# A change to a kernel

A Trainium2 kernel in raw Bass. Each change is traced through the code before it is run; then its result is given, and at the end why.

## The inputs

The reference program's inputs, by name, type and shape:

~~~text
x: float32 [128, 64, 128]
ctx_768: float32 [128, 64, 96]
g_xattn: float32 [2]
g_ffn: float32 [2]
L0_xattn_Wq: float32 [128, 512]
L0_xattn_Wk: float32 [96, 512]
L0_xattn_Wv: float32 [96, 512]
L0_xattn_Wo: float32 [512, 128]
L0_xattn_bo: float32 [128]
L0_ffn_gate_query: float32 [16, 128]
L0_ffn_log_temp: float32 []
L0_ffn_w1: float32 [16, 128, 512]
L0_ffn_b1: float32 [16, 512]
L0_ffn_w2: float32 [16, 512, 128]
L0_ffn_b2: float32 [16, 128]
L1_xattn_Wq: float32 [128, 1024]
L1_xattn_Wk: float32 [96, 1024]
L1_xattn_Wv: float32 [96, 1024]
L1_xattn_Wo: float32 [1024, 128]
L1_xattn_bo: float32 [128]
L1_ffn_Wr: float32 [128, 8]
L1_ffn_br: float32 [8]
L1_ffn_W1: float32 [8, 128, 128]
L1_ffn_b1: float32 [8, 128]
L1_ffn_W2: float32 [8, 128, 128]
L1_ffn_b2: float32 [8, 128]
~~~

## The kernel

This version passes the check below. Parts that the changes do not touch are left out, as marked.

~~~python
from contextlib import ExitStack
import concourse.bass as bass
from concourse import mybir
F32 = mybir.dt.float32
F16 = mybir.dt.float16
U32 = mybir.dt.uint32
I32 = mybir.dt.int32
ALU = mybir.AluOpType
ACT = mybir.ActivationFunctionType
AX = mybir.AxisListType
P = 128
B, N, D, DC = 128, 64, 128, 96
NT = B * N // P
DH = 64
NE, CAP, DFF = 16, 32, 512
FT = DFF // P
ITERS = 6
NE1, TOPK = 8, 2
EPS = 1e-5
class Step:
    def __init__(self, reg, mult, off):
        self.reg, self.mult, self.off = reg, mult, off
# ... lines 23 to 26 left out
    def div(self, g):
        return Step(self.reg, self.mult // g, self.off // g)
    def mod(self, m):
        assert self.reg is None or self.mult % m == 0
        return self.off % m
    def inside(self, n):
        return True if self.reg is not None else 0 <= self.off < n
    def upto(self, n):
        return self if self.reg is not None or self.off <= n else Step(None, 0, n)
    def times(self, k, add=0):
# ... lines 37 to 45 left out
def wait(eng, sem, step, per=1, add=0):
    if isinstance(sem, Counter):
        sem, add = sem.handle, add + sem.start
    if step.reg is None and step.times(per, per + add) <= 0:
        return
    eng.wait_ge(sem, step.times(per, per + add))
def pipeline(eng, body, first, last, lo, hi, unroll):
    a = -(-lo // unroll) * unroll
    n = max(0, (hi - a) // unroll)
    b = a + n * unroll
    for j in range(first, a):
        body(Step(None, 0, j))
    if n:
        with eng.Fori(0, n) as i:
            for u in range(unroll):
                body(Step(i, unroll, a + u))
    for j in range(b, last):
        body(Step(None, 0, j))
# ... lines 64 to 66 left out
def _build(nc, whole, I, out):
    made = {}
    def sb(ctx, name, shape, dt):
        made[name] = made.get(name, 0) + 1
        return ctx.enter_context(nc.sbuf_tensor(f"{name}_{made[name]}", shape, dt))
    def ps(ctx, name, shape, dt):
        made[name] = made.get(name, 0) + 1
        return ctx.enter_context(nc.psum_tensor(f"{name}_{made[name]}", shape, dt))
# ... lines 75 to 96 left out
    eps_col = sb(whole, "eps_col", [P, 1], F32)
# ... lines 98 to 101 left out
    stats = sb(whole, "stats", [P, NT, 6], F32)
    mean = sb(whole, "mean", [P, NT], F32)
    rstd = sb(whole, "rstd", [P, NT], F32)
    xv = I["x"].rearrange("b n d -> (b n) d").rearrange("(t p) d -> p t d", p=P)
    cv = I["ctx_768"].rearrange("b n d -> (b n) d").rearrange("(t p) d -> p t d", p=P)
# ... lines 107 to 112 left out
    def queue_stats(e, t):
        return e.bn_stats(tile_of(t, stats), tile_of(t, x))
    S0 = Sems("init")
    with nc.Block() as block:
        @block.scalar
        def _(e):
            n = load_all(e, S0["gates"], [(gates[:, 0:2], I["g_xattn"].partition_broadcast(P)),
                                        (gates[:, 2:4], I["g_ffn"].partition_broadcast(P))])
            e.wait_ge(S0["gates"], n)
            e.wait_ge(S0["zero"], 1)
            e.activation(tanh_g[:], gates[:], ACT.Tanh, bias=zero_col[:]).then_inc(S0["tanh"], 1)
            e.wait_ge(S0["tanh"], 1)
            e.activation(half_g[:], tanh_g[:, 3:4], ACT.Copy, scale=1.0 / TOPK)
        @block.vector
        def _(e):
            e.memset(zero_col[:], 0.0).then_inc(S0["zero"], 1)
            e.memset(eps_col[:], EPS)
            for q in range(4):
                e.memset(block_of_p[32 * q:32 * q + 32, :], float(N * (q % 2)))
            e.wait_ge(S0["iota"], 1)
            e.tensor_scalar(token_of_p[64:P, :], token_of_p[64:P, :], -float(N), None, ALU.add)
        @block.gpsimd
        def _(e):
            e.memset(ident16[:], 0.0).then_inc(S0["id"], 1)
            e.memset(ident32[:], 0.0).then_inc(S0["id"], 1)
            e.wait_ge(S0["id"], 2)
            for m in (ident16, ident32):
                e.affine_select(out=m[:], in_=m[:], compare_op=ALU.not_equal, fill=1.0, base=0,
                                pattern=[[-1, P]], channel_multiplier=1)
            e.iota(token_of_p[:], [[0, 1]], base=0, channel_multiplier=1,
                   allow_small_or_imprecise_dtypes=True).then_inc(S0["iota"], 1)
            e.iota(iota[:], [[1, P]], base=0, channel_multiplier=0,
                   allow_small_or_imprecise_dtypes=True)
    def split(e_act, e_dve, s, k, raw, hi, lo):
        if e_act is not None:
            e_act.activation(hi, raw, ACT.Copy).then_inc(s["w_hi"], 1)
        if e_dve is not None:
            e_dve.wait_ge(s["w_hi"], k + 1)
            e_dve.tensor_tensor(lo, raw, hi, ALU.subtract).then_inc(s["w_lo"], 1)
    def products(pairs):
        (lh, ll), (rh, rl) = pairs
        return [(lh, rh), (lh, rl), (ll, rh)]
    def matmul3(e, to, left, right, start=True, stop=True, **flags):
        three = products((left, right))
# ... lines 157 to 200 stand in the diff
        def half(hp):
            return slice(64 * hp, 64 * hp + 64)
        def tensor(e):
            e.wait_ge(s["w"], 16 * 5)
# ... lines 205 to 228 left out
        def parts(g, hl):
# ... lines 230 to 232 left out
        def scalar(e):
            for g in range(G):
# ... lines 235 to 237 left out
                e.activation(wqT[:], psW[:, 0], ACT.Copy).then_inc(s["wT_scalar"], 1)
                e.activation(wkT[:], psW[:, 1, :, 0:DC], ACT.Copy).then_inc(s["wT_scalar"], 1)
                for n, (frm, to) in enumerate(parts(g, 0)):
                    e.wait_ge(s["fold"], 2 * g + n + 1)
                    e.activation(to, frm, ACT.Copy).then_inc(s["fold_hi"], 1)
        def vector(e):
            for g in range(G):
# ... lines 245 to 247 left out
                e.tensor_copy(wvT[:], psW[:, 2, :, 0:DC]).then_inc(s["wT_vector"], 1)
                for n, ((frm, to), (_, hi)) in enumerate(zip(parts(g, 1), parts(g, 0))):
                    e.wait_ge(s["fold_hi"], 2 * g + n + 1)
                    e.tensor_tensor(to, frm, hi, ALU.subtract).then_inc(s["fold_lo"], 1)
        return tensor, scalar, vector
    def attention(tag, G, Wq, Wk, Wv, Wo, bo, gate, ew=None):
        first = ew is not None
        U = NT * G
        INNER = 512 * G
        s = Sems(tag)
        with ExitStack() as c:
            AT = sb(c, "AT", [DC, 2, G, 8, D], F16)
# ... lines 260 to 265 stand in the diff
                w1v = I["L0_ffn_w1"].rearrange("e d f -> d e f")
                w2v = I["L0_ffn_w2"].rearrange("e (k p) d -> p e k d", p=P)
                def load_w1(e, n):
                    e.dma_start(rawe[:, 0], w1v[:, bass.ds(n.value, 1), :].rearrange("d e f -> d (e f)"))\
                     .then_inc(s["ew1"], 16)
                def load_w2(e, n):
                    e.dma_start(rawe[:, 1].rearrange("p (k d) -> p k d", d=D),
# ... lines 273 to 279 stand in the diff
                wvT = sb(cw, "wvT", [P, 4, DC], F32)
                psW = ps(cw, "psW", [P, 3, 4, P], F32)
                psA = ps(cw, "psA", [P, 2, 512], F32)
                psB = ps(cw, "psB", [P, 2, 512], F32)
                if first:
                    raw_b2 = sb(cw, "raw_b2", [64, NE * D], F32)
                    hi_b2 = sb(cw, "hi_b2", [64, NE * D], F16)
                raw_o = raw[:, 3, :].rearrange("p (k d) -> p k d", d=D)
                weights = [(raw[:, 0, :], Wq), (raw[0:DC, 1, :], Wk), (raw[0:DC, 2, :], Wv),
                           (raw_o, Wo.rearrange("(k p) d -> p k d", p=P))]
                fold_tensor, fold_scalar, fold_vector = fold_weights(
                    s, G, (raw[:, 0, :], raw[0:DC, 1, :], raw[0:DC, 2, :], raw_o),
                    wqT, wkT, wvT, AT, Bw, psW, psA, psB)
                with nc.Block() as block:
                    @block.sync
# ... lines 295 to 353 stand in the diff
            vB = sb(c, "vB", [P, 2, 2, 2, 4, D], F16)
            E = sb(c, "E", [P, 2, 8, N], F32)
            Ph = sb(c, "Ph", [P, 2, 2, 4, P], F16)
            PT = sb(c, "PT", [P, 2, 2, 4, P], F16)
# ... lines 358 to 363 left out
            psV = ps(c, "psV", [P, 2, 512], F32)
# ... lines 365 to 369 left out
            psC = psXC[0:DC, P:2 * P].bitcast(F16).rearrange("p (k t) -> p k t", k=2)
            def half(hp):
                return slice(64 * hp, 64 * hp + 64)
            class Unit:
                def __init__(self, j, k):
                    self.j = j - k
                    self.on = self.j.inside(U)
# ... lines 377 to 385 stand in the diff
                    def body(j):
# ... lines 387 to 397 stand in the diff
                        if not a.opens:
                            return
# ... lines 400 to 417 stand in the diff
                        a, a1, a2, a3 = (Unit(j, k) for k in range(4))
                        def values(a, b, name):
# ... lines 420 to 426 stand in the diff
                        def keys(a, b):
                            wait(e, s[f"uc{b}"], a.j - 1)
# ... lines 429 to 435 stand in the diff
                            wait(e, s["ct" if first else "xt"], a.t - 1)
                            e.transpose(psX, xn[:, a.tp, :], ident32[:]).then_inc(s["X"], 1)
                        if a2.on:
                            values(a2, 1, "b")
                        if first and a.on:
# ... lines 441 to 445 left out
                        if a3.on:
# ... lines 447 to 451 left out
                            for n, (pl, vl) in enumerate(((0, 0), (0, 1), (1, 0))):
                                for pair in range(4):
                                    for b in range(2):
                                        last = e.matmul(psY[half(b), 0:D], PT[:, a3.par, pl, pair, half(b)],
# ... lines 456 to 458 left out
                            last.then_inc(s["PV"], 1)
                        if a.on:
                            if a.opens:
# ... lines 462 to 468 stand in the diff
                            values(a1, 0, "a")
                        if a2.on:
                            wait(e, s["plo"], a2.j)
# ... lines 472 to 489 left out
                def _(e):
                    def body(j):
                        a, a1, a2 = (Unit(j, k) for k in range(3))
                        def value_hi(a, b, name):
                            wait(e, s["V" + name], a.j)
                            wait(e, s["PV"], a.j - 2)
                            e.activation(vB[:, a.par, 0, b].rearrange("p k d -> p (k d)"), psV[:, b, :],
                                         ACT.Copy).then_inc(s["vh" + name], 1)
                        if first and a.on:
                            wait(e, s["C"], a.t - 2)
                            e.activation(cc[:, a.tp, 0, :], tile_of(a.t, ctx32), ACT.Copy).then_inc(s["chi"], 1)
                        if a.opens:
                            wait(e, s["X"], a.t - 2)
                            e.activation(xn[:, a.tp, :], tile_of(a.t, x), ACT.Identity, bias=column_of(a.t, nmr),
                                         scale=column_of(a.t, rstd)).then_inc(s["ln"], 1)
                        if a2.on:
                            value_hi(a2, 0, "a")
                        if a.opens:
                            wait(e, s["X"], a.t)
                            wait(e, s["S"], a.j - G - 1)
                            e.activation(xT[:, a.tp, :], psX, ACT.Copy).then_inc(s["xt"], 1)
                        if a2.on:
                            wait(e, s["mul"], a2.j)
                            wait(e, s["T"], a2.j - 2)
                            e.activation(Ph[:, a2.par, 0].rearrange("p k t -> p (k t)"),
                                         E[:, a2.par].rearrange("p h l -> p (h l)"), ACT.Copy)\
# ... lines 516 to 524 stand in the diff
                            wait(e, s["sub"], a1.j)
                            e.activation(E[:, a1.par], E[:, a1.par], ACT.Exp, bias=zero_col[:], scale=DH ** -0.5)\
                             .then_inc(s["exp"], 1)
                        if a.on:
                            wait(e, s["S"], a.j - 2)
                            for b in range(2):
# ... lines 531 to 537 stand in the diff
                        a, a1, a2 = (Unit(j, k) for k in range(3))
                        if first and a.on:
                            wait(e, s["chi"], a.t)
                            e.tensor_tensor(cc[:, a.tp, 1, :], tile_of(a.t, ctx32), cc[:, a.tp, 0, :], ALU.subtract)\
# ... lines 542 to 548 left out
                        if a.opens:
                            wait(e, s["ln"], a.t)
                            e.tensor_tensor(tile_of(a.t, x), tile_of(a.t, x), bo_rep[:], ALU.add).then_inc(s["bo"], 1)
# ... lines 552 to 556 left out
                        if first and a.on:
                            turn = a.j.mod(4)
                            n = (a.j - turn).div(4)
                            w = ew.w1 if turn < 2 else ew.w2.rearrange("p h e k d -> p h e (k d)")
                            hi, lo = (w[:, hl, bass.ds(n.value, 1), :].rearrange("p e f -> p (e f)") for hl in range(2))
                            if turn % 2 == 0:
                                wait(e, s["ew1" if turn == 0 else "ew2"], n, 16)
                                e.tensor_copy(hi, rawe[:, turn // 2]).then_inc(s["ew_hi"], 1)
                            else:
                                wait(e, s["ew_hi"], n, 2, turn // 2 - 1)
                                e.tensor_tensor(lo, rawe[:, turn // 2], hi, ALU.subtract).then_inc(s["ew_lo"], 1)
# ... lines 568 to 574 stand in the diff
                            e.tensor_tensor(vB[:, a.par, 1, b].rearrange("p k d -> p (k d)"), psV[:, b, :],
                                            vB[:, a.par, 0, b].rearrange("p k d -> p (k d)"), ALU.subtract)\
                             .then_inc(s["vl" + name], 1)
                        if a1.on:
                            wait(e, s["exp"], a1.j)
                            wait(e, s["mul"], a1.j - 2)
                            e.tensor_reduce(den[:, a1.par, :], E[:, a1.par], AX.X, ALU.add).then_inc(s["den"], 1)
                            wait(e, s["den"], a1.j)
                            e.reciprocal(rden[:, a1.par, :], den[:, a1.par, :]).then_inc(s["rden"], 1)
# ... lines 584 to 588 left out
                        if a.on:
# ... lines 590 to 593 left out
                            e.tensor_tensor(E[:, a.par], psS[:], top[:].unsqueeze(2).broadcast_to([P, 8, N]),
                                            ALU.subtract).then_inc(s["sub"], 1)
                        if a3.closes:
                            wait(e, s["res"], a3.t)
                            queue_stats(e, a3.t)
                        if a1.on:
                            value_lo(a1, 0, "a")
                        if a2.closes:
                            wait(e, s["PV"], a2.j)
# ... lines 603 to 609 stand in the diff
            self.w1 = sb(c, "ew1", [P, 2, NE, DFF], F16)
            self.w2 = sb(c, "ew2", [P, 2, NE, FT, D], F16)
            self.b1T = sb(c, "eb1T", [P, NE * FT], F32)
            self.b2 = sb(c, "eb2", [64, NE, D], F16)
            self.gq = sb(c, "gq32", [NE, D], F32)
            self.temp = sb(c, "temp", [P, 3], F32)
    def expert_choice(tag, gate, ew):
# ... lines 617 to 622 left out
    def select_tokens(tag, ew, idx16, gate_slot, tok_slot):
        s = Sems(tag)
        temp = ew.temp
        with ExitStack() as c:
            lg = sb(c, "lg", [P, NE, N], F32)
            rs = sb(c, "rs", [P, N], F32)
            lg_dram = nc.dram_tensor("gate_logits", [B, NE, N], F32).ap()
            rs_dram = nc.dram_tensor("token_scale", [NT, P], F32).ap()
# ... lines 631 to 637 stand in the diff
                gq = sb(cl, "gq", [P, 2, 32], F16)
                xh = sb(cl, "xh", [P, 2, 2, LT, D], F16)
                xT = sb(cl, "xTs", [P, 2, 2, LT, P], F16)
                L = sb(cl, "L", [P, 2, P], F32)
                psX = ps(cl, "psXs", [P, 2, 2, LT, P], F16)
                psL = ps(cl, "psL", [P, 2, 512], F32)
                psG = ps(cl, "psG", [P, 512], F32)
                with nc.Block() as block:
                    @block.sync
                    def _(e):
                        e.wait_ge(s["rsT"], 1)
                        e.dma_start(rs_dram, rsT[:]).then_inc(s["rs_out"], 16)
                        e.wait_ge(s["rs_out"], 16)
                        e.dma_start(rs[:], rs_dram.rearrange("t (b n) -> (t b) n", n=N)).then_inc(s["rs"], 16)
                        for j in range(STEPS):
                            e.wait_ge(s["l"], j + 1)
                            for k in range(LT):
                                t = LT * j + k
                                e.dma_start(lg_dram[2 * t:2 * t + 2].rearrange("b e n -> e b n"),
                                            L[32 * k:32 * k + NE, j % 2, :].rearrange("e (b n) -> e b n", n=N))\
                                 .then_inc(s[f"lg_out{j % 2}"], 16)
                        for par in range(2):
                            e.wait_ge(s[f"lg_out{par}"], 16 * LT * STEPS // 2)
                        e.dma_start(lg[:], lg_dram).then_inc(s["lg"], 16)
                        e.wait_ge(s["lg"], 16)
                        e.wait_ge(s["rs"], 16)
                    @block.tensor
                    def _(e):
# ... lines 666 to 677 left out
                        for j in range(STEPS):
# ... lines 679 to 688 left out
                            if j == 2:
                                e.wait_ge(s["rstd"], 1)
                                e.wait_ge(s["gq_lo"], 1)
                                e.transpose(psG[0:NT, P:2 * P], rstd[:], ident32[:]).then_inc(s["rT"], 1)
# ... lines 693 to 696 left out
                    def _(e):
                        def hi(j):
                            if j >= 2:
                                e.wait_ge(s["X"], j - 1)
                            e.activation(xh[:, j % 2, 0], x[:, LT * j:LT * j + LT, :], ACT.Copy).then_inc(s["x_hi"], 1)
                        def out(j):
                            e.wait_ge(s["L"], j + 1)
                            if j >= 2:
# ... lines 705 to 711 stand in the diff
                        e.activation(temp[:, 1:2], temp[:, 0:1], ACT.Exp, bias=zero_col[:], scale=-1.0).then_inc(s["rt"], 1)
                        for j in range(STEPS):
                            if j + 2 < STEPS:
                                hi(j + 2)
                            if j == 2:
                                e.wait_ge(s["rT"], 1)
                                e.activation(rsT[:], psG[0:NT, P:2 * P], ACT.Copy).then_inc(s["rsT"], 1)
                            out(j)
                    @block.gpsimd
                    def _(e):
                        for j in range(STEPS):
                            e.wait_ge(s["x_hi"], j + 1)
                            e.tensor_tensor(xh[:, j % 2, 1], x[:, LT * j:LT * j + LT, :], xh[:, j % 2, 0], ALU.subtract)\
                             .then_inc(s["x_lo"], 1)
                    @block.vector
                    def _(e):
                        e.memset(gq[:], 0.0).then_inc(s["gq_zero"], 1)
                        e.wait_ge(s["gq_zero"], 1)
                        e.tensor_reduce(gsum[:, 0:1], ew.gq[:], AX.X, ALU.add).then_inc(s["gsum"], 1)
                        e.wait_ge(s["gsum"], 1)
# ... lines 732 to 740 stand in the diff
                                e.wait_ge(s["L"], j - 1)
                            e.tensor_copy(xT[:, j % 2], psX[:, j % 2]).then_inc(s["xT"], 1)
                        e.wait_ge(s["rs"], 16)
                        e.wait_ge(s["rt"], 1)
                        e.tensor_scalar(rs[:], rs[:], temp[:, 1:2], None, ALU.mult).then_inc(s["rs_t"], 1)
# ... lines 746 to 758 left out
            with nc.Block() as block:
# ... lines 760 to 770 left out
                def _(e):
                    for axis, halves in enumerate(views):
                        for hf, (tv, zv, mx, mb, tot, tb) in enumerate(halves):
                            e.wait_ge(s[f"z{axis}"], hf + 1)
                            e.activation(zv, zv, ACT.Exp, bias=zero_col[:]).then_inc(s[f"e{axis}"], 1)
                        if axis == 0:
                            for hf, (tv, zv, mx, mb, tot, tb) in enumerate(halves):
                                e.wait_ge(s["s0"], hf + 1)
                                e.activation(tot, tot, ACT.Ln, bias=zero_col[:]).then_inc(s["l0"], 1)
                @block.vector
                def _(e):
                    for axis, halves in enumerate(views):
                        for tv, zv, mx, mb, tot, tb in halves:
                            e.tensor_reduce(mx, tv, AX.X, ALU.max).then_inc(s[f"m{axis}"], 1)
                        for hf, (tv, zv, mx, mb, tot, tb) in enumerate(halves):
                            e.wait_ge(s[f"m{axis}"], hf + 1)
                            e.tensor_tensor(zv, tv, mb, ALU.subtract).then_inc(s[f"z{axis}"], 1)
                        for hf, (tv, zv, mx, mb, tot, tb) in enumerate(halves):
                            e.wait_ge(s[f"e{axis}"], hf + 1)
                            e.tensor_reduce(tot, zv, AX.X, ALU.add).then_inc(s[f"s{axis}"], 1)
                        if axis == 0:
                            for hf, (tv, zv, mx, mb, tot, tb) in enumerate(halves):
                                e.wait_ge(s["l0"], hf + 1)
                                e.tensor_tensor(mx, mx, tot, ALU.add).then_inc(s["u0"], 1)
                            for hf, (tv, zv, mx, mb, tot, tb) in enumerate(halves):
                                e.wait_ge(s["u0"], hf + 1)
                                e.tensor_tensor(tv, tv, mb, ALU.subtract).then_inc(s["t0"], 1)
                            e.wait_ge(s["t0"], 2)
                        else:
                            for hf, (tv, zv, mx, mb, tot, tb) in enumerate(halves):
                                e.wait_ge(s["s1"], hf + 1)
                                e.reciprocal(tot, tot).then_inc(s["r1"], 1)
                            for hf, (tv, zv, mx, mb, tot, tb) in enumerate(halves):
                                e.wait_ge(s["r1"], hf + 1)
                                e.tensor_tensor(tv, zv, tb, ALU.mult).then_inc(s["p"], 1)
                            e.wait_ge(s["p"], 2)
                    for k in range(ITERS - 1):
                        for axis, halves in enumerate(views):
                            done = 4 * k + 2 * axis
                            for tv, zv, mx, mb, tot, tb in halves:
                                e.tensor_reduce(tot, tv, AX.X, ALU.add).then_inc(s["ps"], 1)
                            for hf, (tv, zv, mx, mb, tot, tb) in enumerate(halves):
                                e.wait_ge(s["ps"], done + hf + 1)
                                e.reciprocal(tot, tot).then_inc(s["pr"], 1)
                            for hf, (tv, zv, mx, mb, tot, tb) in enumerate(halves):
                                e.wait_ge(s["pr"], done + hf + 1)
                                e.tensor_tensor(tv, tv, tb, ALU.mult).then_inc(s["p"], 1)
# ... lines 818 to 844 left out
                def _(e):
                    for k in range(NE):
                        e.wait_ge(s["idx"], k // 4 + 1)
                        for q in range(4):
                            e.matmul(psG[32 * q:32 * q + 32, k, :], vals[:, k, :], ident32[:, q::4],
                                     start=True, stop=True)
                            last = e.matmul(psI[32 * q:32 * q + 32, k, :], idx32[:, k, :], ident32[:, q::4],
                                            start=True, stop=True)
                    last.then_inc(s["slots"], 1)
        s.close()
    def run_experts(tag, gate, ew, idx16, gate_slot, tok_slot):
        s = Sems(tag)
        w1, w2, b1T, b2 = ew.w1, ew.w2, ew.b1T, ew.b2
# ... lines 858 to 863 left out
        with ExitStack() as c:
# ... lines 865 to 881 left out
                def _(e):
                    for n in seeded.values():
                        e.sem_inc(n.handle, n.start)
                @block.vector
                def _(e):
                    e.memset(ones[:], 1.0)
            def flat(G, per, i, mult, off):
                reg = 0 if isinstance(G, int) else G * per
                if isinstance(G, int):
                    off += G * per
                if i is not None:
                    reg = reg + i * mult
# ... lines 894 to 936 left out
            with nc.Block() as block:
                @block.tensor
                def _(e):
# ... lines 940 to 957 left out
                    def body(a):
# ... lines 959 to 1016 left out
                def _(e):
                    for k in range(GT + 1):
# ... lines 1019 to 1021 left out
                        e.activation(xn[:, k % 2, 0], xnf[:, k % 2], ACT.Copy).then_inc(s["x_hi"], 1)
# ... lines 1023 to 1028 left out
                    def body(a):
                        j, par = a.j, a.par
                        def others():
                            if a.has(-1):
                                wait(e, s["gated"], j - 1)
                                wait(e, seeded["A"], j - 2)
                                e.activation(eo[:, 0], eo32[:], ACT.Copy).then_inc(s["eo_hi"], 1)
# ... lines 1036 to 1044 left out
                        for ft in range(FT):
                            if ft == 2:
                                others()
                            if a.has(1):
# ... lines 1049 to 1051 left out
                                e.activation(g32[:, ft, :], psH[:, ft, :], ACT.Gelu_apprx_tanh,
                                             bias=b1T[:, bass.ds(a.expert(1) * FT + ft, 1)]).then_inc(s["gelu"], 1)
# ... lines 1054 to 1060 left out
                def _(e):
# ... lines 1062 to 1090 left out
                    def body(a):
# ... lines 1092 to 1127 left out
                    def residual(G):
                        wait(e, seeded["A"], At(G, NE - 1).j)
                        for q in range(2):
                            xs = x[:].rearrange("p (t h) d -> p t h d", h=2)[:, bass.ds(G * RT, RT), q, :]
                            last = e.scalar_tensor_tensor(xs, psA[:, q], gate, xs, ALU.mult, ALU.add)
# ... lines 1133 to 1138 left out
    def routed(tag, so):
        norm_statistics(tag + "n")
        s = Sems(tag)
        with ExitStack() as c:
# ... lines 1143 to 1147 left out
            with ExitStack() as cr:
# ... lines 1149 to 1153 left out
                x0 = sb(cr, "x0", [P, D], F32)
# ... lines 1155 to 1169 left out
                psC = ps(cr, "psC", [P, 512], F32)
                psB = ps(cr, "psB", [P, 512], F32)
                dram = nc.dram_tensor("choices", [B, TOPK], U32)
                with nc.Block() as block:
                    @block.sync
                    def _(e):
                        load_all(e, s["w"], [(raw[:, 0], I["L1_ffn_W1"].rearrange("e d f -> d e f")),
                                             (raw[:, 1], I["L1_ffn_W2"].rearrange("e d f -> d e f"))])
                        load_all(e, s["c"], [(wr32[:], I["L1_ffn_Wr"]), (br[:], I["L1_ffn_br"].partition_broadcast(P)),
                                             (b12[:, 0], I["L1_ffn_b1"]), (b12[:, 1], I["L1_ffn_b2"])])
                        load_all(e, s["x0"], [(x0[bp::2, :], x[64 * bp:64 * bp + 1, :, :]) for bp in range(2)])
                        e.wait_ge(s["at"], 1)
                        e.dma_start(dram.ap(), at[:]).then_inc(s["choices"], 16)
                        e.wait_ge(s["choices"], 16)
                        e.dma_start(erow[:], dram.ap().rearrange("b k -> (b k)").unsqueeze(0)).then_inc(s["erow"], 16)
                        e.wait_ge(s["erow"], 16)
                    @block.gpsimd
                    def _(e):
                        e.iota(i8[:], [[1, NE1]], base=0, channel_multiplier=0,
                               allow_small_or_imprecise_dtypes=True).then_inc(s["i8"], 1)
                    parts = [(wr32[:], wr[:, 0], wr[:, 1]), (xn0[:], xh0[:, 0], xh0[:, 1]),
                             (raw[:, 0], w1[:, 0], w1[:, 1]), (raw[:, 1], w2[:, 0], w2[:, 1])]
                    @block.scalar
                    def _(e):
                        e.wait_ge(s["var"], 1)
                        e.activation(sd[:, 0:1], mv[:, 1:2], ACT.Sqrt, bias=eps_col[:]).then_inc(s["sd"], 1)
                        e.wait_ge(s["c"], 64)
                        split(e, None, s, 0, *parts[0])
                        e.wait_ge(s["ln0"], 1)
                        split(e, None, s, 1, *parts[1])
                        e.wait_ge(s["w"], 32)
                        split(e, None, s, 2, *parts[2])
                        split(e, None, s, 3, *parts[3])
# ... lines 1203 to 1259 left out
            TS = 2
# ... lines 1261 to 1274 left out
            with nc.Block() as block:
                @block.tensor
                def _(e):
# ... lines 1278 to 1282 left out
                    def body(j):
# ... lines 1284 to 1323 left out
                def _(e):
                    def body(j):
                        if (j - 1).inside(STEPS):
                            par = (j - 1).mod(2)
                            wait(e, s["bias"], j - 1)
                            wait(e, s["h_lo"], j - 2)
                            e.activation(g32[:], a32[:], ACT.Gelu, bias=zero_col[:]).then_inc(s["gelu"], 1)
                            wait(e, s["gelu"], j - 1)
                            wait(e, s["O"], j - 3)
                            e.activation(h[:, par, 0], g32[:], ACT.Copy).then_inc(s["h_hi"], 1)
                        if (j + 3).inside(STEPS):
                            par = (j + 3).mod(2)
                            wait(e, s["ln"], j + 3)
                            wait(e, s["X"], j + 1)
                            e.activation(xn[:, par, 0], xnf[:, par], ACT.Copy).then_inc(s["x_hi"], 1)
                    pipeline(e, body, -3, STEPS + 1, 6, STEPS - 4, 2)
                @block.vector
                def _(e):
                    def body(j):
# ... lines 1343 to 1362 left out
                        if j.inside(STEPS):
                            wait(e, s["H"], j)
                            wait(e, s["gelu"], j - 1)
                            bias = b1s[:, bass.ds(j.times(2 * TS), 2 * TS), :].rearrange("p b k -> p (b k)")
# ... lines 1367 to 1384 left out
                def _(e):
                    for k in range(0, NT, 8):
                        e.wait_ge(s["res"], (k + 8) // TS)
                        e.dma_start(ov[:, k:k + 8, :], x[:, k:k + 8, :]).then_inc(so, 16)
                    e.wait_ge(so, 16 * NT // 8)
        s.close()
    S0.close()
    with ExitStack() as c:
        ew = ExpertWeights(c)
# ... lines 1394 to 1418 left out
~~~

## The check

Each version is built for the chip and then run in the instruction-level simulator with its race detector on. The run must end, and the outputs must be finite and agree with the reference within bounds. A version can fail by a data race, a semaphore race, a deadlock, NaN or inf, wrong values, a read of memory that it has not written, or a refusal by the build. The simulator fills memory that was never written with NaN and refuses most reads of bytes that still belong to an earlier tile. The race detector takes semaphore waits and drains, with what follows from them, as order. Queue order serves between TensorE's matmuls and transposes, except in the row-tile case below; on another engine it does not order a compute instruction's write after an earlier compute instruction's read, whatever the distance. It also counts as data races, when nothing orders them, two engines on one PSUM bank and 32-partition quadrant, reads included; two matmuls from different row tiles of one tiling mode into one bank and quadrant; and two Pool instructions in which different Q7 cores both read or both write the same 16 partitions, the cores being counted from each operand's start partition. A wait on an engine's compute instruction covers its earlier compute instructions. Most reads of SBUF or PSUM bytes last written under another tensor's name are refused, padding included.

## Change 1, to the kernel above

~~~diff
--- before.py
+++ after.py
@@ -157,44 +157,45 @@
         for n, (a, b) in enumerate(three):
             last = e.matmul(to, a, b, start=start and n == 0, stop=stop and n == 2, **flags)
         return last
-    def queue_norm_vector(e, s, lnt):
-        me, mo = stats[:, :, 1], stats[:, :, 4]
-        e.tensor_tensor(lnt[:, 0, :], me, mo, ALU.subtract).then_inc(s["v"], 1)
-        e.tensor_tensor(lnt[:, 1, :], stats[:, :, 2], stats[:, :, 5], ALU.add).then_inc(s["v"], 1)
-        e.tensor_tensor(lnt[:, 2, :], me, mo, ALU.add).then_inc(s["v"], 1)
-        e.wait_ge(s["v"], 3)
-        e.tensor_scalar(mean[:], lnt[:, 2, :], 0.5, None, ALU.mult)
-        e.scalar_tensor_tensor(lnt[:, 0, :], lnt[:, 0, :], D / 4.0, lnt[:, 0, :],
-                               ALU.mult, ALU.mult).then_inc(s["v"], 1)
-        e.wait_ge(s["v"], 4)
-        e.tensor_tensor(lnt[:, 1, :], lnt[:, 1, :], lnt[:, 0, :], ALU.add).then_inc(s["v"], 1)
-        e.wait_ge(s["sqrt"], 1)
-        e.reciprocal(rstd[:], lnt[:, 2, :]).then_inc(s["rstd"], 1)
-    def queue_norm_scalar(e, s, lnt):
-        e.wait_ge(s["v"], 5)
-        e.activation(lnt[:, 2, :], lnt[:, 1, :], ACT.Sqrt, bias=eps_col[:], scale=1.0 / D).then_inc(s["sqrt"], 1)
-    def load_x(e, s):
-        for c in range(0, NT, 16):
-            e.dma_start(x[:, c:c + 16, :], xv[:, c:c + 16, :]).then_inc(s[f"x{c}"], 16)
-    def queue_first_stats(e, s):
-        for c in range(0, NT, 16):
-            e.wait_ge(s[f"x{c}"], 16)
-            with e.Fori(0, 2) as i:
-                for u in range(8):
-                    last = queue_stats(e, Step(i, 8, c + u))
-                    last.then_inc(s["stats"], 1)
-        e.wait_ge(s["stats"], NT)
+    def queue_norm(e, s, lnt, part, tiles):
+        me, mo = stats[:, tiles, 1], stats[:, tiles, 4]
+        a, b, v, y = (lnt[:, k, tiles] for k in range(4))
+        n = 16 * part
+        e.tensor_tensor(a, me, mo, ALU.subtract).then_inc(s["v"], 1)
+        e.tensor_tensor(b, stats[:, tiles, 2], stats[:, tiles, 5], ALU.add).then_inc(s["v"], 1)
+        e.tensor_tensor(v, me, mo, ALU.add).then_inc(s["v"], 1)
+        e.wait_ge(s["v"], n + 3)
+        e.tensor_scalar(mean[:, tiles], v, 0.5, None, ALU.mult).then_inc(s["v"], 1)
+        e.scalar_tensor_tensor(a, a, D / 4.0, a, ALU.mult, ALU.mult).then_inc(s["v"], 1)
+        e.wait_ge(s["v"], n + 5)
+        e.tensor_tensor(b, b, a, ALU.add).then_inc(s["v"], 1)
+        e.wait_ge(s["v"], n + 6)
+        e.tensor_scalar(v, b, 1.0 / D, EPS, ALU.mult, ALU.add).then_inc(s["v"], 1)
+        e.wait_ge(s["v"], n + 7)
+        e.tensor_scalar(y.bitcast(I32), v.bitcast(I32), -0.5, 1597463007.0, ALU.mult, ALU.add).then_inc(s["v"], 1)
+        for k in range(3):
+            e.wait_ge(s["v"], n + 8 + 3 * k)
+            e.scalar_tensor_tensor(a, y, -0.5, y, ALU.mult, ALU.mult).then_inc(s["v"], 1)
+            e.wait_ge(s["v"], n + 9 + 3 * k)
+            e.tensor_tensor(b, a, v, ALU.mult).then_inc(s["v"], 1)
+            e.wait_ge(s["v"], n + 10 + 3 * k)
+            if k < 2:
+                e.scalar_tensor_tensor(y, b, 1.5, y, ALU.add, ALU.mult).then_inc(s["v"], 1)
+        last = e.scalar_tensor_tensor(rstd[:, tiles], b, 1.5, y, ALU.add, ALU.mult)
+        return last
+    def queue_shift(e, s, part, tiles, nmr):
+        e.wait_ge(s["rstd"], part + 1)
+        e.scalar_tensor_tensor(nmr[:, tiles], mean[:, tiles], -1.0, rstd[:, tiles], ALU.mult, ALU.mult)\
+         .then_inc(s["nmr"], 1)
+    ALL = slice(0, NT)
     def norm_statistics(tag):
         s = Sems(tag)
         with ExitStack() as c:
-            lnt = sb(c, "lnt", [P, 3, NT], F32)
+            lnt = sb(c, "lnt", [P, 4, NT], F32)
             with nc.Block() as block:
                 @block.vector
                 def _(e):
-                    queue_norm_vector(e, s, lnt)
-                @block.scalar
-                def _(e):
-                    queue_norm_scalar(e, s, lnt)
+                    queue_norm(e, s, lnt, 0, ALL)
         s.close()
     def fold_weights(s, G, raw, wqT, wkT, wvT, AT, Bw, psW, psA, psB):
         raw_q, raw_k, raw_v, raw_o = raw
@@ -260,6 +261,7 @@
             Bw = sb(c, "Bw", [DC, 2, G, 2, 4, D], F16)
             bo_rep = sb(c, "bo_rep", [P, D], F32)
             nmr = sb(c, "nmr", [P, NT], F32)
+            lnt = sb(c, "lnt", [P, 4, NT], F32)
             if first:
                 ctx32 = sb(c, "ctx32", [P, NT, DC], F32)
                 rawe = sb(c, "rawe", [P, 2, DFF], F32)
@@ -273,7 +275,6 @@
                                 w2v[:, bass.ds(n.value, 1)].rearrange("p e k d -> p (e k) d"))\
                      .then_inc(s["ew2"], 16)
             with ExitStack() as cw:
-                lnt = sb(cw, "lnt", [P, 3, NT], F32)
                 raw = sb(cw, "raw", [P, 4, INNER], F32)
                 wqT = sb(cw, "wqT", [P, 4, P], F32)
                 wkT = sb(cw, "wkT", [P, 4, DC], F32)
@@ -295,59 +296,63 @@
                     def _(e):
                         load_all(e, s["w"], weights + [(bo_rep[:], bo.partition_broadcast(P))])
                         if first:
-                            load_x(e, s)
+                            def load_x(lo, hi):
+                                e.dma_start(x[:, lo:hi, :], xv[:, lo:hi, :]).then_inc(s[f"x{lo}"], 16)
+                            def load_c(lo, hi):
+                                e.dma_start(ctx32[:, lo:hi, :], cv[:, lo:hi, :]).then_inc(s[f"c{lo}"], 16)
+                            load_x(0, 8)
+                            load_c(0, 8)
+                            load_w1(e, Step(None, 0, 0))
+                            load_x(8, 16)
+                            load_w2(e, Step(None, 0, 0))
+                            load_c(8, 16)
+                            for t in range(16, NT, 16):
+                                load_x(t, t + 16)
+                                load_c(t, t + 16)
+                            e.dma_start(ew.gq[:], I["L0_ffn_gate_query"]).then_inc(s["gq"], 16)
+                            e.dma_start(ew.temp[:, 0:1], I["L0_ffn_log_temp"].partition_broadcast(P))\
+                             .then_inc(s["temp"], 16)
                             with nc.allow_non_contiguous_dma("a small bias, transposed once"):
                                 e.dma_start(ew.b1T[:], I["L0_ffn_b1"].rearrange("e (k p) -> p (e k)", p=P))\
                                  .then_inc(s["b1"], 16)
-                            e.dma_start(ew.gq[:], I["L0_ffn_gate_query"]).then_inc(s["gq"], 16)
-                            e.dma_start(ew.temp[:, 0:1], I["L0_ffn_log_temp"].partition_broadcast(P))\
-                             .then_inc(s["temp"], 16)
-                            e.wait_ge(s["b2_zero"], 2)
-                            for r in (0, 32):
-                                e.dma_start(raw_b2[r:r + 1, :], I["L0_ffn_b2"].rearrange("e d -> (e d)").unsqueeze(0))\
-                                 .then_inc(s["b2"], 16)
-                            for t in range(0, NT, 16):
-                                e.dma_start(ctx32[:, t:t + 16, :], cv[:, t:t + 16, :]).then_inc(s[f"c{t}"], 16)
-                            for t in range(0, NT, 16):
-                                e.wait_ge(s[f"c{t}"], 16)
-                            for name in ("b1", "gq", "temp"):
-                                e.wait_ge(s[name], 16)
                     @block.gpsimd
                     def _(e):
                         if first:
                             b2_flat = ew.b2[:].rearrange("p e d -> p (e d)")
-                            e.memset(raw_b2[:], 0.0).then_inc(s["b2_zero"], 1)
                             e.memset(b2_flat, 0.0).then_inc(s["b2_zero"], 1)
-                            e.wait_ge(s["b2_zero"], 2)
                             e.wait_ge(s["b2"], 32)
-                            e.tensor_copy(hi_b2[:], raw_b2[:]).then_inc(s["b2_hi"], 1)
-                            e.wait_ge(s["b2_hi"], 1)
-                            e.tensor_copy(b2_flat[0:1], hi_b2[0:1]).then_inc(s["b2_pair"], 1)
-                            e.wait_ge(s["b2_pair"], 1)
+                            e.wait_ge(s["b2_zero"], 1)
+                            e.tensor_copy(b2_flat[0:1], raw_b2[0:1]).then_inc(s["b2_hi"], 1)
+                            e.tensor_copy(hi_b2[32:33], raw_b2[32:33]).then_inc(s["b2_hi"], 1)
+                            e.wait_ge(s["b2_hi"], 2)
                             e.tensor_tensor(b2_flat[32:33], raw_b2[32:33], hi_b2[32:33], ALU.subtract)
                     @block.tensor
                     def _(e):
                         fold_tensor(e)
                     @block.scalar
                     def _(e):
-                        if not first:
-                            queue_norm_scalar(e, s, lnt)
+                        if first:
+                            for r in (0, 32):
+                                e.dma_start(raw_b2[r:r + 1, :], I["L0_ffn_b2"].rearrange("e d -> (e d)").unsqueeze(0))\
+                                 .then_inc(s["b2"], 16)
                         fold_scalar(e)
-                        if first:
-                            queue_norm_scalar(e, s, lnt)
                     @block.vector
                     def _(e):
-                        if not first:
-                            queue_norm_vector(e, s, lnt)
+                        if first:
+                            e.wait_ge(s["x0"], 16)
+                            for t in range(8):
+                                queue_stats(e, Step(None, 0, t)).then_inc(s["stats"], 1)
+                            e.wait_ge(s["stats"], 8)
+                            queue_norm(e, s, lnt, 0, slice(0, 8)).then_inc(s["rstd"], 1)
+                            queue_shift(e, s, 0, slice(0, 8), nmr)
+                        else:
+                            queue_norm(e, s, lnt, 0, ALL).then_inc(s["rstd"], 1)
+                            queue_shift(e, s, 0, ALL, nmr)
                         e.wait_ge(s["w"], 16 * 5)
                         e.tensor_scalar(bo_rep[:], bo_rep[:], gate, None, ALU.mult)
                         fold_vector(e)
-                        if first:
-                            queue_first_stats(e, s)
-                            queue_norm_vector(e, s, lnt)
-                        e.wait_ge(s["rstd"], 1)
-                        e.scalar_tensor_tensor(nmr[:], mean[:], -1.0, rstd[:], ALU.mult, ALU.mult)
-            cT = sb(c, "cT", [DC, 2, 2, P], F16)
+            RING = 4 if first else 2
+            cT = sb(c, "cT", [DC, RING, 2, P], F16)
             xn = sb(c, "xna", [P, 2, D], F32)
             xT = sb(c, "xTa", [P, 2, P], F32)
             u = sb(c, "u", [P, 2, 8, P], F32)
@@ -377,9 +382,10 @@
                     self.par = self.j.mod(2)
                     self.g = self.j.mod(2 * G) % G
                     self.t, self.tp = self.j.div(G), (self.j.mod(2 * G) // G) % 2
+                    self.ring = (self.j.mod(RING * G) // G) % RING
                     self.opens, self.closes = self.on and self.g == 0, self.on and self.g == G - 1
-            def ring(t, tp):
-                return (t - tp).div(2)
+            def ring(t, slot):
+                return (t - slot).div(RING)
             with nc.Block() as block:
                 @block.sync
                 def _(e):
@@ -387,11 +393,11 @@
                         a = Unit(j, 0)
                         if first and a.par == 0:
                             turn = a.j.mod(4)
-                            if turn == 0:
+                            if turn == 0 and (a.j.reg is not None or a.j.off > 0):
                                 n = a.j.div(4)
                                 wait(e, s["ew_lo"], n, 2, -2)
                                 load_w2(e, n)
-                            elif (a.j + 2).inside(U):
+                            elif turn == 2 and (a.j + 2).inside(U):
                                 n = (a.j - 2).div(4) + 1
                                 wait(e, s["ew_lo"], n, 2, -3)
                                 load_w1(e, n)
@@ -400,18 +406,18 @@
                         if first:
                             wait(e, s["ct"], a.t)
                             e.dma_start(context_T[bass.ds(a.t.value, 1)].rearrange("o p k -> p (o k)"),
-                                        cT[:, a.tp].rearrange("p h t -> p (h t)")).then_inc(s[f"stored{a.tp}"], 16)
+                                        cT[:, a.ring].rearrange("p h t -> p (h t)")).then_inc(s[f"stored{a.ring}"], 16)
                         else:
                             wait(e, s["Vb"], a.j - G - 1)
-                            e.dma_start(cT[:, a.tp].rearrange("p h t -> p (h t)"),
+                            e.dma_start(cT[:, a.ring].rearrange("p h t -> p (h t)"),
                                         context_T[bass.ds(a.t.value, 1)].rearrange("o p k -> p (o k)"))\
-                             .then_inc(s[f"ctx{a.tp}"], 16)
-                    if first:
-                        load_w1(e, Step(None, 0, 0))
+                             .then_inc(s[f"ctx{a.ring}"], 16)
                     pipeline(e, body, 0, U, 4, U - 4, 4)
                     if first:
-                        for tp in range(2):
-                            e.wait_ge(s[f"stored{tp}"], 16 * NT // 2)
+                        for slot in range(RING):
+                            e.wait_ge(s[f"stored{slot}"], 16 * NT // RING)
+                        for name in ("b1", "gq", "temp"):
+                            e.wait_ge(s[name], 16)
                 @block.tensor
                 def _(e):
                     def body(j):
@@ -420,7 +426,7 @@
                             wait(e, s["vl" + name], a.j - 1)
                             for n, (cl, bl) in enumerate(((0, 0), (0, 1), (1, 0))):
                                 for hp in range(2):
-                                    last = e.matmul(psV[half(hp), b, :], cT[:, a.tp, cl, half(b)],
+                                    last = e.matmul(psV[half(hp), b, :], cT[:, a.ring, cl, half(b)],
                                                     Bw[:, bl, a.g, hp].rearrange("p k d -> p (k d)"),
                                                     start=n == 0, stop=n == 2)
                             last.then_inc(s["V" + name], 1)
@@ -429,7 +435,7 @@
                             for h in range(4 * b, 4 * b + 4):
                                 last = matmul3(e, psU[:, b, P * (h % 4):P * (h % 4) + P],
                                                (AT[:, 0, a.g, h, :], AT[:, 1, a.g, h, :]),
-                                               (cT[:, a.tp, 0, :], cT[:, a.tp, 1, :]))
+                                               (cT[:, a.ring, 0, :], cT[:, a.ring, 1, :]))
                             last.then_inc(s[f"U{b}"], 1)
                         if a.opens:
                             wait(e, s["ln"], a.t)
@@ -462,7 +468,7 @@
                                 if first:
                                     wait(e, s["ct"], a.t)
                                 else:
-                                    wait(e, s[f"ctx{a.tp}"], ring(a.t, a.tp), 16)
+                                    wait(e, s[f"ctx{a.ring}"], ring(a.t, a.ring), 16)
                             keys(a, 0)
                             keys(a, 1)
                         if a1.on:
@@ -516,9 +522,9 @@
                              .then_inc(s["phi"], 1)
                         if first and a.on:
                             wait(e, s["C"], a.t)
-                            wait(e, s["Vb"], a.j - 2)
-                            wait(e, s[f"stored{a.tp}"], ring(a.t, a.tp) - 1, 16)
-                            e.activation(cT[:, a.tp], psC, ACT.Copy).then_inc(s["ct"], 1)
+                            wait(e, s["Vb"], a.j - RING)
+                            wait(e, s[f"stored{a.ring}"], ring(a.t, a.ring) - 1, 16)
+                            e.activation(cT[:, a.ring], psC, ACT.Copy).then_inc(s["ct"], 1)
                         if a2.on:
                             value_hi(a2, 1, "b")
                         if a1.on:
@@ -531,7 +537,14 @@
                                 wait(e, s[f"U{b}"], a.j)
                                 e.activation(u[:, a.par, 4 * b:4 * b + 4].rearrange("p h l -> p (h l)"),
                                              psU[:, b, :], ACT.Copy).then_inc(s[f"uc{b}"], 1)
-                    pipeline(e, body, 0, U + 2, 4, U, 4)
+                    if first:
+                        parts = (0, 8, 16, 32, 48, U)
+                        for part, (lo, hi) in enumerate(zip(parts, parts[1:])):
+                            e.wait_ge(s["nmr"], part + 1)
+                            e.wait_ge(s[f"c{lo}"], 16)
+                            pipeline(e, body, lo, hi + 2 * (hi == U), max(lo, 4), hi, 4)
+                    else:
+                        pipeline(e, body, 0, U + 2, 4, U, 4)
                 @block.gpsimd
                 def _(e):
                     def body(j):
@@ -568,7 +581,7 @@
                     pipeline(e, body, 0, U + 2, 4, U, 4)
                 @block.vector
                 def _(e):
-                    def body(j):
+                    def body(j, ahead=()):
                         a, a1, a2, a3 = (Unit(j, k) for k in range(4))
                         def value_lo(a, b, name):
                             wait(e, s["vh" + name], a.j)
@@ -603,7 +616,28 @@
                             wait(e, s["bo"], a2.t)
                             e.scalar_tensor_tensor(tile_of(a2.t, x), psY[:, 0:D], gate, tile_of(a2.t, x),
                                                    ALU.mult, ALU.add).then_inc(s["res"], 1)
-                    pipeline(e, body, 0, U + 3, 4, U, 4)
+                        for k in ahead:
+                            queue_stats(e, a.j + k).then_inc(s["stats"], 1)
+                    def norm(part, tiles):
+                        e.wait_ge(s["stats"], tiles.stop)
+                        queue_norm(e, s, lnt, part, tiles).then_inc(s["rstd"], 1)
+                        queue_shift(e, s, part, tiles, nmr)
+                    if first:
+                        for j in range(8):
+                            if j % 4 == 0:
+                                e.wait_ge(s[f"x{8 + 2 * j}"], 16)
+                            body(Step(None, 0, j), (8 + j, 9 + j))
+                            if j == 3:
+                                norm(1, slice(8, 16))
+                        pipeline(e, lambda j: body(j, (16,)), 8, 16, 8, 16, 4)
+                        norm(2, slice(16, 32))
+                        for part, lo in ((3, 16), (4, 32)):
+                            e.wait_ge(s[f"x{lo + 16}"], 16)
+                            pipeline(e, lambda j: body(j, (16,)), lo, lo + 16, lo, lo + 16, 4)
+                            norm(part, slice(lo + 16, lo + 32))
+                        pipeline(e, body, 48, U + 3, 48, U, 4)
+                    else:
+                        pipeline(e, body, 0, U + 3, 4, U, 4)
         s.close()
     class ExpertWeights:
         def __init__(self, c):
@@ -631,7 +665,7 @@
             with ExitStack() as cl:
                 LT = 4
                 STEPS = NT // LT
-                lnt = sb(cl, "lnt", [P, 3, NT], F32)
+                lnt = sb(cl, "lnt", [P, 4, NT], F32)
                 rsT = sb(cl, "rsT", [NT, P], F32)
                 gsum = sb(cl, "gsum", [NE, 2], F32)
                 gqc = sb(cl, "gqc", [NE, D], F32)
@@ -705,7 +739,6 @@
                                 e.wait_ge(s[f"lg_out{j % 2}"], 16 * LT * (j // 2))
                             e.activation(L[:, j % 2], psL[:, j % 2, 0:P], ACT.Copy).then_inc(s["l"], 1)
                         hi(0)
-                        queue_norm_scalar(e, s, lnt)
                         e.wait_ge(s["gqT"], 1)
                         e.activation(gq[:, 0, 0:NE], psG[:, 0:NE], ACT.Copy).then_inc(s["gq_hi"], 1)
                         hi(1)
@@ -732,9 +765,9 @@
                         e.tensor_scalar(gsum[:, 1:2], gsum[:, 0:1], -1.0 / D, None, ALU.mult).then_inc(s["gmean"], 1)
                         e.wait_ge(s["gmean"], 1)
                         e.tensor_scalar(gqc[:], ew.gq[:], gsum[:, 1:2], None, ALU.add).then_inc(s["gqc"], 1)
-                        queue_norm_vector(e, s, lnt)
                         e.wait_ge(s["gq_hi"], 1)
                         e.tensor_tensor(gq[:, 1, 0:NE], psG[:, 0:NE], gq[:, 0, 0:NE], ALU.subtract).then_inc(s["gq_lo"], 1)
+                        queue_norm(e, s, lnt, 0, ALL).then_inc(s["rstd"], 1)
                         for j in range(STEPS):
                             e.wait_ge(s["X"], j + 1)
                             if j >= 2:
~~~

### Trace

1. Hunks in order.
 - `queue_norm` replaces the Sqrt pair: four rows of `lnt`, semaphore `v`, `mean`, `rstd`; `queue_shift` writes `nmr`; `load_x` and `queue_first_stats` go.
 - `norm_statistics`: vector only, `lnt` [P,4,NT].
 - `attention`: `lnt` moves from `cw` to `c`.
 - Fold block: new DMA order with `x0,x8,x16,x32,x48` and `c0,...,c48`; `b2` DMAs move to scalar; only tiles 0..7 get statistics; `cT` has RING slots.
 - `Unit.ring`, sync loads of `rawe`, `stored`/`ctx` semaphores, matmul operands of `cT`.
 - Scalar pipeline split in parts, each behind `nmr` and `c{lo}`.
 - Vector body gets `ahead` statistics and `norm(part, tiles)` between pipelines.
 - `select_tokens`: `queue_norm` after `gq_lo`.

2. `queue_norm` counts, part 0. Three writes give v=3; `mean` and `a` give 5; `b` 6; `v` 7; `y` 8. k=0 waits 8, 9, 10 and leaves 11; k=1 waits 11, 12, 13 and leaves 14; k=2 waits 14, 15, 16. Sixteen per part equals `n = 16 * part`. Does a rewrite outrun a read? `v` is rewritten after n+6, past the `mean` read at 4; `b` by `a*v` after n+9, past its read at 7; `y` after n+10, past its read at 9. The waits close each one.

3. Values. The integer start `-0.5*bits + 1597463007` goes through fp32, since the Trainium skill says VectorE converts integers and is exact only below 2^24. That loses low bits of a first guess only. Then `a=-0.5*y*y`, `b=a*v`, `y=(b+1.5)*y` is Newton for 1/sqrt(v), three times. The variance is the old one with `1.0 / D` and `EPS` explicit. The rounding is harmless.

4. Fold block. For `first`, vector waits `x0` 16, does eight statistics, waits `stats` 8, then norm 0 and `nmr`=1. On gpsimd, `b2` 32 and `b2_zero` 1 precede the copies; `hi_b2[32:33]` is written from `raw_b2[32:33]` and read after `b2_hi` 2, so only written rows are read. The x and c DMAs can cross the block's end, but x and `ctx32` outlive `cw`, and each DMA's semaphore is waited later. `b1`, `gq`, `temp` are waited at the end of sync in the main block, before `select_tokens`.

5. Sizes. `cT` grows from 2 to 4 slots of 512 bytes, 1 KiB more; `lnt` is 4·64·4 = 1024 bytes and now lives through the main block. The total cannot be formed from the printed lines.

6. `cT` ring. Scalar writes slot t%4 after `wait(e, s["Vb"], a.j - RING)`, meaning Vb ≥ j-3, so unit j-4's last value matmul is done, and its keys matmuls come before that on TensorE. `stored{slot}` waits ring-1. For t=8: slot 0, ring 2, stored0 ≥ 32, which is the stores of t=0 and t=4. The store of t=4 has landed, so nothing races. The final wait of 16·64/4 matches 16 stores per slot.

7. `rawe`. Expert 0 is loaded in the fold block; sync skips turn 0 at j=0, then at j=2 loads `w1` of 1 after ew_lo ≥ 2·1+2-3 = 1, and at j=4 loads `w2` of 1 after ew_lo ≥ 2+2-2 = 2. Each buffer's last reader is covered.

8. Statistics ahead (G is 1 for `first`: 64 units serve 16 experts of four turns). j=0..7 covers tiles 8+2j and 9+2j, that is 8..23; j=8..15 covers 24..31; then 32..47 and 48..63. x8 is waited at j=0, x16 at j=4, x32 at 16, x48 at 32. The `stats` counts 16, 32, 48, 64 are met at the norms. Rewriting `stats` at `a3.closes` touches t=j-3, whose norm ended long before.

9. Does the gating cross engines without a cycle? Scalar runs `e.wait_ge(s["nmr"], part + 1)` before bodies 0, 8, 16, 32, 48. Vector gives nmr=2 after its body 3, nmr=3 after body 15, nmr=4 after body 31, nmr=5 after body 47. The question is whether vector body j can end without scalar body j+1.

10. Vector body j has `if a1.on: value_lo(a1, 0, "a")`, whose first line is `wait(e, s["vh" + name], a.j)` with a = unit j-1, so vha ≥ j. The only increment of `vha` is scalar's `if a2.on: value_hi(a2, 0, "a")`, one per body, on unit j-2. After scalar body m, vha = m-1. Vector body j therefore needs scalar to have passed that line in body j+1.

11. First boundary, 8. Vector body 3 needs vha ≥ 3, given in scalar body 4. Scalar bodies 0..7 need only nmr ≥ 1, which the fold block gave. Norm 1 follows body 3, nmr reaches 2, and scalar enters body 8. This boundary closes.

12. Second boundary, 16. Vector `pipeline(e, lambda j: body(j, (16,)), 8, 16, 8, 16, 4)` must finish body 15 before `norm(2, slice(16, 32))`. Body 15 waits vha ≥ 15. After scalar body 15, vha is 14 (units 0..13). The fifteenth increment is in scalar body 16, behind `e.wait_ge(s["nmr"], 3)`. nmr 3 comes only from `queue_shift` inside norm 2, on the vector queue behind body 15. Vector waits for scalar, scalar for vector.

13. A second edge confirms it. Vector body 15 also has `wait(e, s["PV"], a2.j)`, PV ≥ 14, unit 13. TensorE emits that as `a3` in its body 16, after `wait(e, s["ln"], a.t)`, ln ≥ 17. `ln` 17 is scalar body 16's xn activation, behind the same nmr wait. Could an omitted line supply vha otherwise? The scalar body is printed in full and holds the only `value_hi` for "a".

14. `select_tokens`: scalar's `gq_hi` needs only `gqT`, vector then gives `gq_lo` and `rstd`, and tensor waits both at j==2. No cycle appears in the printed lines.

15. Forecast: the printed order cycles at unit 16 on every schedule, between vector body 15 (vha ≥ 15) and scalar's wait nmr ≥ 3. The accesses before that point are ordered by the waits listed, so the hang should be met first; the space total is the one unformed item.

Verdict before the run: it deadlocks (chance of passing: 4 in 100).

### Result

The version deadlocked.

~~~text
DeadlockException: Deadlock detected!
simulate(): machine quiescent with 6 timeline(s) still parked — deadlock:
  Core 0: ACT waits for DVE, DVE waits for ACT.
  The program has branches, so an instruction said to be still to come may never run.
  Core 0: ACT is stuck at I-1516 (EventSemaphore, just after kernel.py:538): a0_nmr (Sem127) is 2 and must be >= 3. DVE I-2800 (TensorScalarPtr, kernel.py:188) would add 1, but comes 26 instructions after I-2741, where DVE is stuck; 2 more instructions would add to it.
  Core 0: DVE is stuck at I-2741 (TensorTensor, kernel.py:588): a0_vha (Sem157) is 14 and must be >= 15. ACT I-1554 (Activation, kernel.py:502) would add 1, but comes 9 instructions after I-1516, where ACT is stuck; 13 more instructions would add to it.
  Core 0: SP is stuck at I-17602 (FusedRegOps, just before kernel.py:408): a0_ct (Sem129) is 16 and must be >= 17. ACT I-1570 (Activation, kernel.py:527) would add 1, but comes 17 instructions after I-1516, where ACT is stuck; 11 more instructions would add to it.
  Core 0: PL is stuck at I-17649 (FusedRegOps, just before kernel.py:554): a0_chi (Sem155) is 16 and must be >= 17. ACT I-1535 (Activation, kernel.py:506) would add 1, but comes 5 instructions after I-1516, where ACT is stuck; 11 more instructions would add to it.
  Core 0: PE is stuck at I-604 (RegisterAlu, just before kernel.py:443): a0_ln (Sem135) is 16 and must be >= 17. ACT I-1549 (Activation, kernel.py:509) would add 1, but comes 7 instructions after I-1516, where ACT is stuck; 11 more instructions would add to it.
~~~

## Trying a fix

Step 12 found it: ACT stuck at nmr 2 of 3 is scalar's gate before body 16; DVE stuck at vha 14 of 15 is vector body 15. Norms 2, 3 and 4 must each precede vector bodies 15, 31 and 47, so statistics must run further ahead at all three boundaries.

~~~diff
--- before.py
+++ after.py
@@ -624,17 +624,16 @@
                         queue_shift(e, s, part, tiles, nmr)
                     if first:
-                        for j in range(8):
-                            if j % 4 == 0:
+                        for j in range(12):
+                            if j in (0, 4):
                                 e.wait_ge(s[f"x{8 + 2 * j}"], 16)
                             body(Step(None, 0, j), (8 + j, 9 + j))
                             if j == 3:
                                 norm(1, slice(8, 16))
-                        pipeline(e, lambda j: body(j, (16,)), 8, 16, 8, 16, 4)
                         norm(2, slice(16, 32))
-                        for part, lo in ((3, 16), (4, 32)):
-                            e.wait_ge(s[f"x{lo + 16}"], 16)
-                            pipeline(e, lambda j: body(j, (16,)), lo, lo + 16, lo, lo + 16, 4)
-                            norm(part, slice(lo + 16, lo + 32))
-                        pipeline(e, body, 48, U + 3, 48, U, 4)
+                        for part, lo in ((3, 12), (4, 28)):
+                            e.wait_ge(s[f"x{lo + 20}"], 16)
+                            pipeline(e, lambda j: body(j, (20,)), lo, lo + 16, lo, lo + 16, 4)
+                            norm(part, slice(lo + 20, lo + 36))
+                        pipeline(e, body, 44, U + 3, 44, U, 4)
                     else:
                         pipeline(e, body, 0, U + 3, 4, U, 4)
~~~

Bodies 0 to 11 measure tiles 8 to 31; bodies 12 to 27 and 28 to 43 measure 32 to 47 and 48 to 63. Norms follow bodies 11, 27 and 43, four bodies before scalar must pass its gates. Counts remain 32, 48 and 64, and loop starts stay multiples of 4. No tensor grows. The remaining risk is a fault after unit 16, in lines never reached before or left out. Chance of passing: 85 in 100.

The patched version passed the check.

The run confirms that norms 2, 3 and 4, placed after vector bodies 11, 27 and 43, end the cycle and that the values hold; it was not run on a chip. No run tested any of the three moves without the other two. The patch cures the fault and keeps the split. It gives up slack for the loads: `x32` is now waited for before body 12 and `x48` before body 28. Norm 2 could stand as late as after body 14.

## Why change 1 failed

A wait placed between the parts of one engine's loop must not count on work queued behind a wait for that engine's next part. The earlier kernel finished statistics and `nmr` in the fold block and ran scalar's `pipeline(e, body, 0, U + 2, 4, U, 4)` without such a wait.

The code's waits decide it: a chip would hang too (not run), since the Trainium skill's hang guide lists unsatisfiable semaphore waits as a cause.

The trace in hindsight. The forecast was right. Steps 10 to 12 decided it, and step 13's second edge holds as well. The check of the boundary at 8 recounts correctly. Boundaries 32 and 48 have the same cycle; step 9 lists them, but the trace does not follow them, and the failing run never reached them. The patched version passes all three. Step 5's space doubt is settled for the build, since the program reached the simulator. Step 14 rests partly on left-out tensor lines, and step 8's "G is 1" is inferred, the call being left out.

To carry over. When a software-pipelined loop on one engine is split by a wait on work that another engine queues between its own loop bodies, count how far ahead the first engine must be for each of the second engine's bodies to finish; the queued work must come before the body that needs the first engine past the new wait.
